# A change to a kernel

A Trainium2 kernel in raw Bass. Each change is traced through the code before it is run; then its result is given, and at the end why.

## The inputs

From the reference program:

~~~python
kernel_name = 'mk_conv_preact_d4_conv_nchw64_r2_d1e8b8'
~~~

The reference program's inputs, by name, type and shape:

~~~text
x: float32 [32, 32, 32, 32]
L0_conv_Wg: float32 [32, 8]
L0_conv_bg: float32 [8]
L0_conv_Wexp: float32 [8, 32, 32, 3, 3]
L0_conv_bexp: float32 [8, 32]
L1_conv_w_route: float32 [4, 32]
L1_conv_b_route: float32 [4]
L1_conv_w_experts: float32 [4, 32, 32, 3, 3]
L2_conv_codebook: float32 [512, 32]
L3_conv_w_grid: float32 [18, 32]
L3_conv_b_grid: float32 [18]
L3_conv_w_conv: float32 [32, 32, 3, 3]
~~~

## The kernel

This version passes the check below. Parts that the changes do not touch are left out, as marked.

~~~python
from contextlib import ExitStack
import numpy as np
import concourse.bass as bass
from concourse import mybir
ALU = mybir.AluOpType
ACT = mybir.ActivationFunctionType
AX = mybir.AxisListType
F32 = mybir.dt.float32
I32 = mybir.dt.int32
U32 = mybir.dt.uint32
BF16 = mybir.dt.bfloat16
F16 = mybir.dt.float16
B, C, H, W = 32, 32, 32, 32
PIX = H * W
IMG = 4
GROUPS = B // IMG
P = IMG * C
PS = 8
NV = H // PS + 1
PATCHES = NV * NV
# ... lines 21 to 23 left out
CUT = PS * WIN + 1
E0 = 8
HALF = 4
ROWN = NV * PS * PS
E1 = 4
G1 = W + 2
TAPS = 9
CODES = 512
CCH = CODES // 128
TILES = PIX // 128
CORN = 4
TROWS = 9 * 128
XP3 = TROWS + G1 + 2
ROW = TAPS * CORN * C
TC = TAPS * C
EPS = 1e-5
AHEAD = 3
STORED_AHEAD = 16 * (IMG + 1)
PARTS = 3
# ... lines 43 to 45 left out
def build(nc, A, out):
    ctx = ExitStack()
    with ctx:
        def sb(name, shape, dt=F32):
            return ctx.enter_context(nc.sbuf_tensor(name, shape, dt))
        def bank(name):
            return ctx.enter_context(nc.psum_tensor(name, [128, 512], F32))
        def sem(name):
            return ctx.enter_context(nc.semaphore(name))
        ident = sb("ident_sb", [128, 128])
        pick = sb("pick_sb", [IMG * E0, 2 * IMG, 128])
        sume = sb("sume_sb", [128, C])
        same = sb("same_sb", [128, 128])
        iota = sb("iota_sb", [128, CODES], F16)
# ... lines 60 to 62 left out
        bexp = sb("bexp_sb", [128, 2])
# ... lines 64 to 68 left out
        cb2 = sb("cb2", [128, CODES])
        negone = sb("negone", [C, 1])
        codes = sb("codes", [128, CCH * C])
        codes_b = sb("codes_b", [128, PARTS, CCH * C], BF16)
        wgrid = sb("wgrid", [128, IMG * 2 * TAPS])
        bgrid = sb("bgrid", [128, 2 * TAPS])
        wc = sb("wc", [128, 3, C])
        xres = sb("xres", [128, PIX])
        xfin = sb("xfin", [128, PIX])
        xlast = sb("xlast", [128, PIX])
# ... lines 79 to 83 left out
        xp0 = sb("xp0", [128, G0 * G0])
        arena = sb("arena", [128, IMG * PATCHES * CUT])
        xs0 = arena[0:3 * C, :].rearrange("p (i n s) -> p i n s", i=IMG, s=CUT)
        xs3 = arena[:, 0:2 * TROWS].rearrange("p (b n) -> p b n", b=2)
        cells = arena[:, 2 * TROWS:3 * TROWS]
        cbsq = arena[0:C, 0:CODES]
        iota_f = arena[:, CODES:2 * CODES]
        qx = arena[:, 0:PIX].rearrange("p (t c) -> p t c", c=128)
        codes_rest = arena[:, 2 * CODES:2 * CODES + CCH * C]
        rowsum = sb("rowsum", [128, G0, NV])
        lg = sb("lg", [PATCHES, 6, IMG, E0])
# ... lines 95 to 101 stand in the diff
        yb = blocks[:, NV * ROWN:2 * NV * ROWN]
        xp1 = sb("xp1", [128, G1 * G1])
        sm1 = sb("sm1", [128, 4, E1])
        mix = sb("mix", [128, TC])
        bd1 = sb("bd1", [128, TAPS, 128])
        xn2 = sb("xn2", [128, PIX])
        xs2 = sb("xs2", [128, IMG, 128])
        onehot = sb("onehot", [128, 2, CODES], BF16)
        onehot_t = sb("onehot_t", [128, 2, CODES], BF16)
        ident_b = sb("ident_b", [128, 128], BF16)
        top = sb("top", [128, 2, 8])
        code = sb("code", [128, 2, 8], U32)
        q2 = sb("q2", [128, PIX])
        xp3 = sb("xp3", [128, XP3])
# ... lines 116 to 123 left out
        w_slot = sb("w_slot", [128, TILES, TAPS * CORN])
        ring = sb("ring", [128, TILES, ROW])
        pair = sb("pair", [128, TAPS, 2, C])
        samp = sb("samp", [128, TC])
        samp_t = sb("samp_t", [128, 3, 128])
        fin = sb("fin", [128, PIX])
        P0, P1, P2, P3, P4, P5, PT, PO = [bank(f"bank{n}") for n in range(8)]
        PP = [P0, P1, P2, P3, P4]
        SCORES = [P0, P1, P3, P5]
# ... lines 133 to 135 left out
        loaded = sem("loaded")
        zeroed = sem("zeroed")
        sq_ready = sem("sq_ready")
        norms_ready = sem("norms_ready")
        x_loaded = sem("x_loaded")
        x3_ready = sem("x3_ready")
# ... lines 142 to 147 stand in the diff
        diff_ready = sem("diff_ready")
        exp_ready = sem("exp_ready")
# ... lines 150 to 153 left out
        conv0_done = sem("conv0_done")
        relu_done = sem("relu_done")
        gated = sem("gated")
        sum0_done = sem("sum0_done")
        yc_done = sem("yc_done")
# ... lines 159 to 169 left out
        score_done = sem("score_done")
        onehot_ready = sem("onehot_ready")
        turned = sem("turned")
# ... lines 173 to 185 left out
        tile_ready = sem("tile_ready")
        samp_ready = sem("samp_ready")
        samp_turned = sem("samp_turned")
        samp_sb = sem("samp_sb")
        conv3_done = sem("conv3_done")
        fin_ready = sem("fin_ready")
        stored = sem("stored")
# ... lines 193 to 210 stand in the diff
                (w0[:], A["Wexp"]), (bexp[:], A["bexp"]), (bg[:], A["bg"].partition_broadcast(PATCHES)),
            ):
                sp.dma_start(dst, src).then_inc(loaded, 16)
            sp.wait_ge(zeroed, 1)
            for i in range(IMG):
# ... lines 216 to 227 stand in the diff
                sp.sem_inc(sp_passed, 1)
                sp.dma_start(win_dram.rearrange("i (c n) s -> (i c) (n s)", c=C),
                             win.rearrange("p n s -> p (n s)")).then_inc(win_out, 16)
                sp.wait_ge(win_out, 16 * (g + 1))
                sp.sem_inc(sp_passed, 1)
                sp.wait_ge(tabled[IMG - 1], 16 * g)
                sp.sem_inc(sp_passed, 1)
                for i in range(IMG):
                    for dy in range(3):
                        n = CUT if dy == 2 else CUT - 1
# ... lines 238 to 243 stand in the diff
                    sp.dma_start(y_dram[i].rearrange("(p c) s -> c p s", c=C),
                                 yc[C * i:C * (i + 1), :].rearrange("c (p s) -> c p s", s=PS * PS)
# ... lines 246 to 253 stand in the diff
                    for q in range(CORN):
                        f = (q // 2) * G1 + q % 2
                        sp.dma_start(xs3[C * q:C * (q + 1), i % 2, :],
                                     xp3[C * i:C * (i + 1), f:f + TROWS]).then_inc(xs3_loaded[i % 2], 16)
                def write_table(i):
                    sp.wait_ge(cells_sb, 3 * (IMG * g + i + 1))
                    sp.sem_inc(sp_passed, 1)
                    if not isinstance(g, int):
                        sp.wait_ge(samp_ready, TILES * (IMG * (g - 1) + i + 1))
                        sp.sem_inc(sp_passed, 1)
                    sp.dma_start(table[i].rearrange("(n p) c -> p n c", p=128),
                                 cells.rearrange("p (n c) -> p n c", c=128)).then_inc(tabled[i], 16)
                sp.wait_ge(xn3_ready, g + 1)
                shift(0)
                shift(1)
                for i in range(IMG):
                    write_table(i)
# ... lines 271 to 287 stand in the diff
            def seen(n):
                pool.wait_ge(gathered[n % 2], 16 * TAPS * (TILES * IMG // 2 * g + n // 2 + 1))
                pool.sem_inc(tile_ready, 1)
            with pool.Fori(0, GROUPS) as g:
                for i in range(IMG):
                    pool.wait_ge(tabled[i], 16 * (g + 1))
                    for t in range(TILES):
                        n = TILES * i + t
                        pool.wait_ge(granted, IMG * TILES * g + n + 1)
                        pool.sem_inc(pool_passed, 1)
# ... lines 298 to 306 left out
        def _(act):
            for i in range(IMG):
                r = slice(C * i, C * (i + 1))
                act.dma_start(wmix[r], A["w_mix"]).then_inc(loaded, 16)
                act.dma_start(wroute[r], A["w_route"]).then_inc(loaded, 16)
            act.dma_start(broute[:], A["b_route"].partition_broadcast(128)).then_inc(loaded, 16)
            act.dma_start(cb2[0:C, :], A["codebook_t"]).then_inc(loaded, 16)
            act.dma_start(codes[:].rearrange("p (k c) -> p k c", c=C),
                          A["codebook"].rearrange("(k p) c -> p k c", p=128)).then_inc(loaded, 16)
            act.dma_start(iota_f, A["code_iota"]).then_inc(loaded, 16)
            act.dma_start(bgrid[:], A["b_grid"].partition_broadcast(128)).then_inc(loaded, 16)
# ... lines 318 to 360 stand in the diff
                    n = IMG * (TILES * g + t) + i
                    act.wait_ge(score_done, n - 3 + AHEAD)
                    act.copy(xs2[0:C, i, :], xn2[C * i:C * (i + 1), bass.ds(128 * t, 128)]
                             ).then_inc(staged2, 1)
                def turn(t, i):
                    n = IMG * (TILES * g + t) + i
                    act.wait_ge(turned, n + 1 + AHEAD)
                    act.wait_ge(q_done, n - 1 + AHEAD)
                    act.copy(onehot_t[:, i % 2, :], P2[:, :]).then_inc(turned_sb, 1)
                def codes_out(t):
                    act.wait_ge(q_done, IMG * (TILES * g + t + 1) + AHEAD)
                    act.copy(qx[:, bass.ds(t, 1), :].rearrange("p a c -> p (a c)"), P4[:, 0:128]).then_inc(qx_ready, 1)
                def body(t, first, last):
                    for i in range(IMG):
                        if i == 0:
                            stage(t, IMG - 1)
# ... lines 377 to 386 stand in the diff
                with act.Fori(1, TILES - 1) as t:
# ... lines 388 to 393 stand in the diff
                         xp3[:, 0:G1 * G1].rearrange("p (h w) -> p h w", w=G1)[:, 1:H + 1, 1:W + 1]
                         ).then_inc(flat3_ready, 1)
                def cells_copy(i):
                    for b in range(3):
                        act.wait_ge(cells_t, IMG * g + i + 1)
                        if b == 0:
                            if i > 0:
                                act.wait_ge(tabled[i - 1], 16 * (g + 1))
                            else:
                                act.wait_ge(tabled[IMG - 1], 16 * g)
                        m = 512 if b < 2 else 128
# ... lines 405 to 423 stand in the diff
                for h in range(2):
                    dve.bn_stats(stats[:, h, :], src[:, h * 512:(h + 1) * 512])
# ... lines 426 to 428 left out
                dve.tensor_scalar(ve[:], mv[:, 1:2], EPS, None, ALU.add).then_inc(var_ready, 1)
# ... lines 430 to 437 left out
                dve.drain()
                return dve.tensor_scalar(dst, src if len(dst.shape) == 2 else src.rearrange("p (h w) -> p h w", w=W),
# ... lines 440 to 467 stand in the diff
                dve.drain()
                for v in range(NV):
# ... lines 470 to 477 left out
                dve.tensor_reduce(win[:, :, WIN * WIN].rearrange("p (v h) -> p v h", h=NV),
                                  bass.AP(a.tensor, a.offset, [a.ap[0], [PS * NV, NV], [1, NV], [NV, WIN]]),
                                  AX.X, ALU.add)
# ... lines 481 to 488 stand in the diff
                dve.drain()
                dve.tensor_reduce(mx[:, 0], lg[:, 0], AX.X, ALU.max)
# ... lines 491 to 493 left out
                dve.tensor_tensor(lg[:, 1], lg[:, 0], per_image(mx[:, 0]), ALU.subtract).then_inc(diff_ready, 1)
# ... lines 495 to 506 left out
                dve.tensor_tensor(lg[:, 5], lg[:, 4], per_image(mx[:, 1]), ALU.mult).then_inc(route_ready, 1)
                dve.wait_ge(route_t, g + 1)
                dve.tensor_copy(rt_t[:], P0[0:IMG * E0, 64:64 + PATCHES]).then_inc(route_t_sb, 1)
                dve.wait_ge(route_b, g + 1)
# ... lines 511 to 529 stand in the diff
                    y = yb[:, ROWN * v:ROWN * v + PS * PS * (W // PS)].rearrange("p (h r q) -> p r h q", r=PS, q=PS)
                    dve.tensor_tensor(x, x, y, ALU.add)
# ... lines 532 to 547 left out
                for e in range(1, E1):
                    dve.drain()
                    dve.scalar_tensor_tensor(out=mix[:], in0=wmix[:, e, :], scalar=sm1[:, 0, e:e + 1], in1=mix[:],
                                             op0=ALU.mult, op1=ALU.add)
                dve.drain()
# ... lines 553 to 588 stand in the diff
                    dve.tensor_tensor(q2[:, c], PP[h][:, :], xn2[:, c], ALU.subtract)
                dve.tensor_copy(xlast[P - C:P, :], xfin[P - C:P, :]) if not isinstance(g, int) else None
# ... lines 591 to 593 left out
                dve.tensor_tensor(xfin[:], xres[:], q2[:], ALU.add).then_inc(x3_ready, 1)
                dve.drain()
                dve.wait_ge(xs3_loaded[1], 16 * CORN * IMG // 2 * g)
# ... lines 597 to 599 left out
                ht = TILES // 2
                for h in range(2):
                    for a in range(2):
# ... lines 603 to 610 stand in the diff
                                      grid[:, a:a + 1, :].broadcast_to([128, IMG, TILES * TAPS]), ALU.add)
                dve.drain()
# ... lines 613 to 638 left out
                for q in range(CORN):
                    wy = (far if q // 2 else over)[:, 1]
# ... lines 641 to 687 stand in the diff
            pe.sem_inc(score_done, AHEAD)
            pe.sem_inc(q_done, AHEAD)
            pe.sem_inc(turned, AHEAD)
            pe.sem_inc(samp_turned, AHEAD)
# ... lines 692 to 700 stand in the diff
                    m = pe.matmul(P0[0:PATCHES, E0 * i:E0 * (i + 1)], xs0[2 * C:3 * C, i, :, CUT - 1],
                                  wg[2 * C:3 * C, :], start=True, stop=True)
                m.then_inc(logit_ready, 1)
                pe.wait_ge(route_ready, 2 * g + 1)
                pe.sem_inc(pe_passed, 1)
                pe.transpose(P0[0:IMG * E0, 64:64 + PATCHES], lg[:, 5].rearrange("p i e -> p (i e)"),
                             ident[0:PATCHES, 0:PATCHES]).then_inc(route_t, 1)
# ... lines 708 to 713 left out
                pe.sem_inc(pe_passed, 1)
                def conv(v, i):
                    n = IMG * (NV * g + v) + i
                    pe.wait_ge(relu_done, 2 * (n - 1) + AHEAD)
                    for h in range(2):
                        for dx in range(3):
                            a = xs0[:, i, bass.ds(NV * v, NV), dx:CUT - 1]
                            a = bass.AP(a.tensor, a.offset, [a.ap[0], [CUT, NV], [WIN, PS], [1, PS]])
# ... lines 722 to 747 stand in the diff
                grid1 = xp1[:].rearrange("p (h w) -> p h w", w=G1)
                for h in range(2):
                    for k in range(TAPS):
                        y = H // 2 * h + k // 3
# ... lines 752 to 761 stand in the diff
                    pe.wait_ge(staged2, n + 1)
                    pe.wait_ge(onehot_ready, n - 3 + AHEAD)
                    pe.matmul(SCORES[i][:, :], xs2[:, i, :], cb2[:], start=True, stop=True).then_inc(score_done, 1)
                def turn(t, i):
                    n = IMG * (TILES * g + t) + i
                    pe.wait_ge(onehot_ready, n + 1 + AHEAD)
                    pe.wait_ge(turned_sb, n + AHEAD)
                    for c in range(CCH):
                        m = pe.matmul(P2[:, 128 * c:128 * (c + 1)], onehot[:, i % 2, 128 * c:128 * (c + 1)],
                                      ident_b[:], start=True, stop=True)
                    m.then_inc(turned, 1)
                def pick_code(t, i):
                    n = IMG * (TILES * g + t) + i
                    pe.wait_ge(turned_sb, n + 1 + AHEAD)
                    if i == 0:
                        pe.wait_ge(qx_ready, TILES * g + t)
                    for c in range(CCH):
                        for k in range(PARTS):
                            m = pe.matmul(P4[:, C * i:C * (i + 1)], onehot_t[:, i % 2, 128 * c:128 * (c + 1)],
                                          codes_b[:, k, C * c:C * (c + 1)],
                                          start=(c == 0 and k == 0), stop=(c == CCH - 1 and k == PARTS - 1))
                    m.then_inc(q_done, 1)
# ... lines 784 to 809 stand in the diff
                    n = IMG * 2 * TAPS
# ... lines 811 to 813 left out
                def table_t(i):
                    pe.wait_ge(xs3_loaded[i % 2], 16 * CORN * (IMG // 2 * g + i // 2 + 1))
                    pe.wait_ge(cells_sb, 3 * (IMG * g + i))
                    for c in range(TROWS // 128):
                        m = pe.transpose(PP[2 + c // 4][:, 128 * (c % 4):128 * (c % 4 + 1)],
                                         xs3[:, i % 2, 128 * c:128 * (c + 1)], ident[:])
# ... lines 820 to 832 stand in the diff
                    k = min(128, TC - 128 * r)
# ... lines 834 to 850 stand in the diff
    pick = np.zeros((IMG * E0, 2 * IMG, 128), f)
# ... lines 852 to 900 left out
~~~

## The check

Each version is built for the chip and then run in the instruction-level simulator with its race detector on. The run must end, and the outputs must be finite and agree with the reference within bounds. A version can fail by a data race, a semaphore race, a deadlock, NaN or inf, wrong values, a read of memory that it has not written, or a refusal by the build. The simulator fills memory that was never written with NaN and refuses most reads of bytes that still belong to an earlier tile.

## Change 1, to the kernel above

~~~diff
--- before.py
+++ after.py
@@ -95,7 +95,7 @@
         mx = sb("mx", [PATCHES, 3, IMG])
         rt_t = sb("rt_t", [IMG * E0, PATCHES])
         rtb = sb("rtb", [128, 2 * IMG, PATCHES])
-        ex0 = sb("ex0", [128, 2, 2, ROWN])
+        ex0 = sb("ex0", [128, IMG, 2, ROWN])
         blocks = sb("blocks", [128, 2 * NV * ROWN])
         win = blocks[:, 0:PATCHES * WROW].rearrange("p (n s) -> p n s", s=WROW)
         yc = blocks[:, 0:NV * ROWN]
@@ -142,6 +142,7 @@
         var_ready = sem("var_ready")
         sd_ready = sem("sd_ready")
         win_ready = sem("win_ready")
+        prepared = sem("prepared")
         win_out = sem("win_out")
         xs0_loaded = sem("xs0_loaded")
         logit_ready = sem("logit_ready")
@@ -193,18 +194,20 @@
         pe_passed, dve_passed = sem("pe_passed"), sem("dve_passed")
         pool_passed, sp_passed = sem("pool_passed"), sem("sp_passed")
         block = ctx.enter_context(nc.Block())
-        def schedule(eng, front, tile, end):
-            front(0, lambda *a: None, lambda i: None)
+        def schedule(eng, front, image_tiles):
+            front(0, None)
             with eng.Fori(0, GROUPS - 1) as g:
-                front(g + 1, lambda i, t, *a: tile(g, i, t, *a), lambda i: end(g, i))
+                front(g + 1, g)
             for i in range(IMG):
-                tile(GROUPS - 1, i, 0)
-                with eng.Fori(1, TILES) as t:
-                    tile(GROUPS - 1, i, t)
-                end(GROUPS - 1, i)
+                image_tiles(GROUPS - 1, i)
         @block.sync
         def _(sp):
             sp.sem_inc(stored, STORED_AHEAD)
+            def load_x(g):
+                sp.wait_ge(x3_ready, g)
+                sp.dma_start(xres[:], A["x"].rearrange("(g p) n -> g p n", p=P)[bass.ds(g, 1)]
+                             .rearrange("g p n -> (g p) n")).then_inc(x_loaded, 16)
+            load_x(0)
             for dst, src in (
                 (ident[:], A["ident"]), (pick[:], A["pick_expert"]), (sume[:], A["sum_experts"]),
                 (same[:], A["same_image"]), (rank[:], A["first_rank"]), (grid[:], A["grid"]),
@@ -216,12 +219,17 @@
                 r = slice(C * i, C * (i + 1))
                 sp.dma_start(wgrid[r, 2 * TAPS * i:2 * TAPS * (i + 1)], A["w_grid"]).then_inc(loaded, 16)
             sp.dma_start(wg[2 * C:3 * C, :], A["Wg"]).then_inc(loaded, 16)
-            def load_x(g):
-                sp.wait_ge(x3_ready, g)
-                sp.dma_start(xres[:], A["x"].rearrange("(g p) n -> g p n", p=P)[bass.ds(g, 1)]
-                             .rearrange("g p n -> (g p) n")).then_inc(x_loaded, 16)
-            def front(g, tile, end):
-                load_x(g)
+            def store(b, i):
+                if b is None:
+                    return
+                sp.wait_ge(fin_ready, TILES * (IMG * b + i + 1) + AHEAD)
+                sp.wait_ge(stored, 16 * (IMG * b + i) + STORED_AHEAD)
+                rows = A["out"].rearrange("(n p) m -> n p m", p=C)
+                sp.dma_start(rows[bass.ds(IMG * b + i, 1)].rearrange("n p m -> (n p) m"),
+                             fin[C * i:C * (i + 1), :]).then_inc(stored, 16)
+            def front(g, b):
+                if b is not None:
+                    load_x(g)
                 sp.wait_ge(win_ready, g + 1)
                 sp.sem_inc(sp_passed, 1)
                 sp.wait_ge(xs0_loaded, 16 * 3 * IMG * g)
@@ -238,6 +246,7 @@
                         sp.dma_start(xs0[C * dy:C * (dy + 1), i, :, 0:n],
                                      win_dram[i].rearrange("(p c) s -> c p s", c=C)[:, :, dy * WIN:dy * WIN + n]
                                      ).then_inc(xs0_loaded, 16)
+                store(b, 0)
                 sp.wait_ge(yc_done, NV * (g + 1) + AHEAD)
                 sp.wait_ge(y_in, 16 * g)
                 for i in range(IMG):
@@ -246,8 +255,7 @@
                                  ).then_inc(y_out, 16)
                 sp.wait_ge(y_out, 16 * IMG * (g + 1))
                 sp.dma_start(yb[:], y_dram.rearrange("i (c n) s -> (i c) (n s)", c=C)).then_inc(y_in, 16)
-                end(0)
-                end(1)
+                store(b, 1)
                 def shift(i):
                     if i >= 2:
                         sp.wait_ge(cells_t, IMG * g + i - 1)
@@ -271,17 +279,9 @@
                     if i + 2 < IMG:
                         shift(i + 2)
                     if i == 0:
-                        end(2)
-                end(3)
-            def tile(g, i, t):
-                pass
-            def end(g, i):
-                sp.wait_ge(fin_ready, TILES * (IMG * g + i + 1) + AHEAD)
-                sp.wait_ge(stored, 16 * (IMG * g + i) + STORED_AHEAD)
-                rows = A["out"].rearrange("(n p) m -> n p m", p=C)
-                sp.dma_start(rows[bass.ds(IMG * g + i, 1)].rearrange("n p m -> (n p) m"),
-                             fin[C * i:C * (i + 1), :]).then_inc(stored, 16)
-            schedule(sp, front, tile, end)
+                        store(b, 2)
+                store(b, 3)
+            schedule(sp, front, store)
             sp.wait_ge(stored, 16 * B + STORED_AHEAD)
         @block.gpsimd
         def _(pool):
@@ -318,43 +318,47 @@
             for r in range(3):
                 n = min(128, TC - 128 * r)
                 act.dma_start(wc[0:n, r, :], A["w_conv"][128 * r:128 * r + n, :]).then_inc(loaded, 16)
-            act.wait_ge(loaded, LOADS)
             act.sem_inc(relu_done, AHEAD)
             act.sem_inc(turned_sb, AHEAD)
             act.sem_inc(yc_done, AHEAD)
             def root(g, n):
                 act.wait_ge(var_ready, 4 * g + n + 1)
                 act.activation(sd[:], ve[:], ACT.Sqrt).then_inc(sd_ready, 1)
-            def front(g, tile, end):
-                tile(0, 0)
+            def front(g, b):
+                tiles(b, 0, 0, 1)
                 root(g, 0)
-                tile(0, 1)
-                tile(0, 2)
+                if b is None:
+                    act.wait_ge(loaded, LOADS)
+                tiles(b, 0, 1, 6)
                 act.wait_ge(diff_ready, g + 1)
                 act.activation(lg[:, 2], lg[:, 1], ACT.Exp).then_inc(exp_ready, 1)
-                def row(v):
-                    for i in range(IMG):
-                        n = IMG * (NV * g + v) + i
-                        for h in range(2):
-                            act.wait_ge(conv0_done, 2 * n + h + 1)
-                            if h == 0:
-                                act.wait_ge(sum0_done, n - 1 + AHEAD)
-                            act.activation(ex0[:, i % 2, h, :], PP[2 * (i % 2) + h][:, 0:ROWN], ACT.Relu,
-                                           bias=bexp[:, h:h + 1]).then_inc(relu_done, 1)
-                        if i == 1:
-                            tile(0, v + 3)
-                    act.wait_ge(sum0_done, IMG * (NV * g + v + 1) + AHEAD)
-                    act.wait_ge(win_out, 16 * (g + 1))
+                def relu(v, i):
+                    n = IMG * (NV * g + v) + i
+                    for h in range(2):
+                        act.wait_ge(conv0_done, 2 * n + h + 1)
+                        act.activation(ex0[:, i, h, :], PP[2 * (i % 2) + h][:, 0:ROWN], ACT.Relu,
+                                       bias=bexp[:, h:h + 1]).then_inc(relu_done, 1)
+                def sums(v):
+                    act.wait_ge(sum0_done, NV * g + v + 1 + AHEAD)
                     act.copy(yc[:, bass.ds(v * ROWN, ROWN)], P4[:, 0:ROWN]).then_inc(yc_done, 1)
-                with act.Fori(0, NV) as v:
-                    row(v)
-                for t in range(TILES // 2):
-                    tile(1, t)
+                def row(v, i, t):
+                    relu(v, 0)
+                    relu(v, 1)
+                    tiles(b, i, t, t + 1)
+                    relu(v, 2)
+                    tiles(b, i, t + 1, t + 2)
+                    relu(v, 3)
+                row(0, 0, 6)
+                act.wait_ge(win_out, 16 * (g + 1))
+                with act.Fori(1, NV) as v:
+                    sums(v - 1)
+                    row(v, 1, 2 * v - 2)
+                sums(NV - 1)
+                tiles(b, 2, 0, 3)
                 root(g, 1)
                 act.wait_ge(z_ready, g + 1)
                 act.activation(sm1[:, 2, :], sm1[:, 1, :], ACT.Exp, scale=-1.0).then_inc(ez_ready, 1)
-                for t in range(TILES // 2, TILES):
-                    tile(1, t)
+                tiles(b, 2, 3, 7)
                 root(g, 2)
                 act.wait_ge(xn2_ready, g + 1)
                 def stage(t, i):
@@ -377,10 +381,8 @@
                         elif not last:
                             stage(t + 1, i - 1)
                         turn(t, i)
-                        if i == 1:
-                            tile(2, t)
-                            if not first:
-                                codes_out(t - 1)
+                        if i == 1 and not first:
+                            codes_out(t - 1)
                 for i in range(IMG - 1):
                     stage(0, i)
                 body(0, True, False)
@@ -388,6 +390,7 @@
                     body(t, False, False)
                 body(TILES - 1, False, True)
                 codes_out(TILES - 1)
+                tiles(b, 2, 7, 8)
                 root(g, 3)
                 act.wait_ge(xn3_ready, g + 1)
                 act.copy(xn2[:].rearrange("p (h w) -> p h w", w=W),
@@ -405,19 +408,25 @@
                         act.copy(cells[:, 512 * b:512 * b + m], PP[2 + b][:, 0:m]).then_inc(cells_sb, 1)
                 cells_copy(0)
                 cells_copy(1)
-                for t in range(TILES):
-                    tile(3, t)
-                    if t in (2, 5):
-                        cells_copy(2 if t == 2 else 3)
-            def tile(g, i, t):
-                n = TILES * (IMG * g + i) + t
+                tiles(b, 3, 0, 3)
+                cells_copy(2)
+                tiles(b, 3, 3, 6)
+                cells_copy(3)
+                tiles(b, 3, 6, 8)
+            def copy_samples(b, i, t):
+                n = TILES * (IMG * b + i) + t
                 act.wait_ge(samp_turned, n + 1 + AHEAD)
                 act.wait_ge(conv3_done, n + AHEAD)
                 act.copy(samp_t[:, 0:2, :], PT[:, 0:256].rearrange("p (r n) -> p r n", r=2)).then_inc(samp_sb, 1)
                 act.copy(samp_t[0:C, 2, :], PT[0:C, 256:384]).then_inc(samp_sb, 1)
-            def end(g, i):
-                pass
-            schedule(act, front, tile, end)
+            def tiles(b, i, first, end):
+                if b is not None:
+                    for t in range(end - first if isinstance(first, int) else 1):
+                        copy_samples(b, i, first + t)
+            def image_tiles(b, i):
+                with act.Fori(0, TILES) as t:
+                    copy_samples(b, i, t)
+            schedule(act, front, image_tiles)
         @block.vector
         def _(dve):
             def norm(g, n, src, dst):
@@ -440,28 +449,33 @@
                                          mv[:, 0:1], nr[:, 3:4], ALU.subtract, ALU.mult)
             dve.sem_inc(onehot_ready, AHEAD)
             dve.sem_inc(fin_ready, AHEAD)
-            for t in (wgrid[:], xp0[:], xp1[:], xp3[:], bd1[:], xs2[:], cb2[C:2 * C, :], cb2[2 * C:, :]):
-                dve.memset(t, 0.0)
-            dve.drain()
-            dve.memset(xs2[C:C + 1, :, :], 1.0)
-            dve.memset(negone[:], -1.0)
+            dve.memset(wgrid[:], 0.0)
+            dve.memset(xp0[:], 0.0)
             dve.drain()
             dve.sem_inc(zeroed, 1)
-            dve.wait_ge(loaded, LOADS)
-            dve.tensor_copy(iota[:], iota_f)
-            dve.tensor_copy(ident_b[:], ident[:])
-            for k in range(PARTS):
-                dve.tensor_copy(codes_b[:, k, :], codes[:] if k == 0 else codes_rest)
-                dve.drain()
-                if k < PARTS - 1:
-                    dve.tensor_tensor(codes_rest, codes[:] if k == 0 else codes_rest, codes_b[:, k, :], ALU.subtract)
+            def prepare():
+                for t in (xp1[:], xp3[:], bd1[:], xs2[:], cb2[C:2 * C, :], cb2[2 * C:, :]):
+                    dve.memset(t, 0.0)
+                dve.drain()
+                dve.memset(xs2[C:C + 1, :, :], 1.0)
+                dve.memset(negone[:], -1.0)
+                dve.wait_ge(loaded, LOADS)
+                dve.tensor_copy(iota[:], iota_f)
+                dve.tensor_copy(ident_b[:], ident[:])
+                for k in range(PARTS):
+                    dve.tensor_copy(codes_b[:, k, :], codes[:] if k == 0 else codes_rest)
                     dve.drain()
-            dve.tensor_tensor(cbsq, cb2[0:C, :], cb2[0:C, :], ALU.mult).then_inc(sq_ready, 1)
-            dve.wait_ge(norms_ready, 1)
-            dve.tensor_copy(cb2[C:C + 1, :], P0[C:C + 1, :])
-            dve.tensor_scalar(cb2[0:C, :], cb2[0:C, :], 2.0, None, ALU.mult)
-            def front(g, tile, end):
-                tile(0, 0)
+                    if k < PARTS - 1:
+                        dve.tensor_tensor(codes_rest, codes[:] if k == 0 else codes_rest, codes_b[:, k, :],
+                                          ALU.subtract)
+                        dve.drain()
+                dve.tensor_tensor(cbsq, cb2[0:C, :], cb2[0:C, :], ALU.mult).then_inc(sq_ready, 1)
+                dve.wait_ge(norms_ready, 1)
+                dve.tensor_copy(cb2[C:C + 1, :], P0[C:C + 1, :])
+                dve.tensor_scalar(cb2[0:C, :], cb2[0:C, :], 2.0, None, ALU.mult)
+            def front(g, b):
+                clear(b, 0)
+                tiles(b, 0, 0, 1)
                 dve.wait_ge(x_loaded, 16 * (g + 1))
                 grid0 = xp0[:].rearrange("p (h w) -> p h w", w=G0)
                 norm(g, 0, xres[:], grid0[:, 1:H + 1, 1:W + 1])
@@ -481,8 +495,11 @@
                 dve.drain()
                 dve.tensor_scalar(win[:, :, WIN * WIN], win[:, :, WIN * WIN], 1.0 / (WIN * WIN), None, ALU.mult
                                   ).then_inc(win_ready, 1)
-                tile(0, 1)
-                tile(0, 2)
+                if b is None:
+                    prepare()
+                    dve.drain()
+                    dve.sem_inc(prepared, 1)
+                tiles(b, 0, 1, 6)
                 dve.wait_ge(logit_ready, g + 1)
                 dve.tensor_tensor(lg[:, 0], P0[0:PATCHES, 0:IMG * E0].rearrange("p (i e) -> p i e", i=IMG),
                                   bg[:], ALU.add)
@@ -511,19 +528,27 @@
                 dve.tensor_copy(rtb[:], P1[:, 0:2 * IMG * PATCHES].rearrange("p (k n) -> p k n", n=PATCHES)
                                 ).then_inc(route_ready, 1)
                 dve.drain()
-                with dve.Fori(0, NV) as v:
-                    tile(0, v + 3, "samples")
-                    for i in range(IMG):
-                        n = IMG * (NV * g + v) + i
-                        dve.wait_ge(relu_done, 2 * (n + 1) + AHEAD)
-                        e = ex0[:, i % 2].rearrange("p h (n s) -> p h n s", s=PS * PS)
-                        r = rtb[:, 2 * i:2 * i + 2, bass.ds(NV * v, NV)].unsqueeze(3)
-                        dve.tensor_tensor(e, e, r.broadcast_to([128, 2, NV, PS * PS]), ALU.mult
-                                          ).then_inc(gated, 1)
-                    tile(0, v + 3, "sum")
-                end(0)
-                for t in range(TILES // 2):
-                    tile(1, t)
+                def gate(v, i):
+                    n = IMG * (NV * g + v) + i
+                    dve.wait_ge(relu_done, 2 * (n + 1) + AHEAD)
+                    e = ex0[:, i].rearrange("p h (n s) -> p h n s", s=PS * PS)
+                    r = rtb[:, 2 * i:2 * i + 2, bass.ds(NV * v, NV)].unsqueeze(3)
+                    dve.tensor_tensor(e, e, r.broadcast_to([128, 2, NV, PS * PS]), ALU.mult).then_inc(gated, 1)
+                def row(v, i, t):
+                    samples(b, i, t)
+                    gate(v, 0)
+                    gate(v, 1)
+                    samples(b, i, t + 1)
+                    gate(v, 2)
+                    residual(b, i, t)
+                    gate(v, 3)
+                    residual(b, i, t + 1)
+                row(0, 0, 6)
+                clear(b, 1)
+                with dve.Fori(1, NV) as v:
+                    row(v, 1, 2 * v - 2)
+                clear(b, 2)
+                tiles(b, 2, 0, 3)
                 dve.wait_ge(y_in, 16 * (g + 1))
                 for v in range(H // PS):
                     x = xres[:, PS * W * v:PS * W * (v + 1)].rearrange("p (r h q) -> p r h q", r=PS, q=PS)
@@ -553,36 +578,32 @@
                 for i in range(IMG):
                     r = slice(C * i, C * (i + 1))
                     dve.tensor_copy(bd1[r, :, r], mix[r, :].rearrange("p (k o) -> p k o", o=C)).then_inc(bd_ready, 1)
-                for t in range(TILES // 2, TILES):
-                    tile(1, t)
+                tiles(b, 2, 3, 7)
                 for h in range(2):
                     dve.wait_ge(conv1_done, 2 * g + h + 1)
                     x = xres[:, 512 * h:512 * (h + 1)]
                     dve.tensor_tensor(x, x, PP[1 + h][:, :], ALU.add).then_inc(x2_ready, 1)
-                end(1)
                 dve.drain()
                 dve.wait_ge(off_done, g)
                 norm(g, 2, xres[:], xn2[:]).then_inc(xn2_ready, 1)
-                def unit(t, i):
+                def pair_of_units(t, i):
                     n = IMG * (TILES * g + t) + i
-                    dve.wait_ge(score_done, n + 1 + AHEAD)
-                    dve.sem_inc(dve_passed, 1)
-                    dve.max(top[:, i % 2, :], SCORES[i][:, :])
+                    for j in range(2):
+                        dve.wait_ge(score_done, n + j + 1 + AHEAD)
+                        dve.sem_inc(dve_passed, 1)
+                        dve.max(top[:, j, :], SCORES[i + j][:, :])
                     dve.drain()
-                    dve.max_index(code[:, i % 2, :], top[:, i % 2, :], SCORES[i][:, :])
+                    for j in range(2):
+                        dve.max_index(code[:, j, :], top[:, j, :], SCORES[i + j][:, :])
                     dve.drain()
-                    dve.wait_ge(turned, n - 1 + AHEAD)
-                    dve.tensor_scalar(onehot[:, i % 2, :], iota[:], code[:, i % 2, 0:1], None, ALU.is_equal
-                                      ).then_inc(onehot_ready, 1)
-                def units(t):
-                    tile(2, t, "samples")
-                    for i in range(IMG):
-                        unit(t, i)
-                    tile(2, t, "sum")
-                units(0)
-                with dve.Fori(1, TILES) as t:
-                    units(t)
-                end(2)
+                    for j in range(2):
+                        dve.wait_ge(turned, n + j - 1 + AHEAD)
+                        dve.tensor_scalar(onehot[:, j, :], iota[:], code[:, j, 0:1], None, ALU.is_equal
+                                          ).then_inc(onehot_ready, 1)
+                with dve.Fori(0, TILES) as t:
+                    pair_of_units(t, 0)
+                    pair_of_units(t, 2)
+                tiles(b, 2, 7, 8)
                 for h in range(2):
                     c = slice(512 * h, 512 * (h + 1))
                     dve.wait_ge(qx_turned, 2 * g + h + 1)
@@ -603,8 +624,8 @@
                         src = PP[h][:, 0:ht * IMG * 2 * TAPS].rearrange(
                             "p (t i k a) -> p a i t k", t=ht, i=IMG, a=2)[:, a]
                         dst = pos[:, a].rearrange("p i (t k) -> p i t k", k=TAPS)[:, :, ht * h:ht * (h + 1), :]
-                        b = bgrid[:].rearrange("p (k a) -> p a k", a=2)[:, a].unsqueeze(1).unsqueeze(1)
-                        dve.tensor_tensor(dst, src, b.broadcast_to([128, IMG, ht, TAPS]), ALU.add)
+                        bias = bgrid[:].rearrange("p (k a) -> p a k", a=2)[:, a].unsqueeze(1).unsqueeze(1)
+                        dve.tensor_tensor(dst, src, bias.broadcast_to([128, IMG, ht, TAPS]), ALU.add)
                 dve.drain()
                 for a in range(2):
                     dve.tensor_tensor(pos[:, a], pos[:, a],
@@ -641,47 +662,58 @@
                     wx = (far if q % 2 else over)[:, 0]
                     dve.tensor_tensor(wq[:].rearrange("p i t (k q) -> p (i t k) q", q=CORN)[:, :, q], wx, wy, ALU.mult)
                 dve.drain()
-                if isinstance(g, int):
+                if b is None:
                     for t in range(TILES):
                         stage_slot(0, t)
-                for t in range(TILES):
-                    tile(3, t)
-                end(3)
+                clear(b, 3)
+                tiles(b, 3, 0, TILES)
             def stage_slot(i, t):
                 dve.tensor_copy(w_slot[:, bass.ds(t, 1), :], wq[:, i, bass.ds(t, 1), :])
                 dve.tensor_scalar(idx_slot[:, bass.ds(t, 1), :], idx[:, i, bass.ds(t, 1), :], float(G1 + 1), None,
                                   ALU.add).then_inc(granted, 1)
-            def residual(g, i, t):
-                dve.wait_ge(conv3_done, TILES * (IMG * g + i) + t + 1 + AHEAD)
-                src = xlast if i == IMG - 1 and not isinstance(g, int) else xfin
+            def clear(b, i):
+                if b is not None:
+                    dve.wait_ge(stored, 16 * (IMG * (b - 1) + i + 1) + STORED_AHEAD)
+                    dve.sem_inc(dve_passed, 1)
+            def residual(b, i, t):
+                if b is None:
+                    return
+                dve.wait_ge(conv3_done, TILES * (IMG * b + i) + t + 1 + AHEAD)
+                src = xlast if i == IMG - 1 and not isinstance(b, int) else xfin
                 r = slice(C * i, C * (i + 1))
                 dve.tensor_tensor(fin[r, bass.ds(128 * t, 128)], src[r, bass.ds(128 * t, 128)], PO[r, 0:128],
                                   ALU.add).then_inc(fin_ready, 1)
-            def tile(g, i, t, part="both"):
-                if part != "sum":
-                    n = TILES * (IMG * g + i) + t
-                    dve.wait_ge(tile_ready, n + 1)
-                    s = ring[:, bass.ds(t, 1), :].rearrange("p a (n c) -> p (a n) c", c=C)
-                    w = w_slot[:, bass.ds(t, 1), :].rearrange("p a n -> p (a n)").unsqueeze(2)
-                    dve.tensor_tensor(s, s, w.broadcast_to([128, TAPS * CORN, C]), ALU.mult)
-                    dve.drain()
-                    s = ring[:, bass.ds(t, 1), :].rearrange("p a (k y n) -> p (a k) y n", k=TAPS, y=2)
-                    dve.tensor_tensor(pair[:].rearrange("p k x c -> p k (x c)"), s[:, :, 0], s[:, :, 1], ALU.add)
-                    dve.drain()
-                    if not (isinstance(g, int) and i == IMG - 1):
-                        stage_slot((i + 1) % IMG, t)
-                    dve.wait_ge(samp_turned, n + AHEAD)
-                    dve.tensor_tensor(samp[:].rearrange("p (k c) -> p k c", c=C), pair[:, :, 0], pair[:, :, 1],
-                                      ALU.add).then_inc(samp_ready, 1)
-                if part != "samples":
-                    if isinstance(t, int) and t == 0:
-                        dve.wait_ge(stored, 16 * (IMG * (g - 1) + i + 1) + STORED_AHEAD)
-                        dve.sem_inc(dve_passed, 1)
-                    else:
-                        residual(g, i, t - 1)
-            def end(g, i):
-                residual(g, i, TILES - 1)
-            schedule(dve, front, tile, end)
+            def samples(b, i, t):
+                if b is None:
+                    return
+                n = TILES * (IMG * b + i) + t
+                dve.wait_ge(tile_ready, n + 1)
+                s = ring[:, bass.ds(t, 1), :].rearrange("p a (n c) -> p (a n) c", c=C)
+                w = w_slot[:, bass.ds(t, 1), :].rearrange("p a n -> p (a n)").unsqueeze(2)
+                dve.tensor_tensor(s, s, w.broadcast_to([128, TAPS * CORN, C]), ALU.mult)
+                dve.drain()
+                s = ring[:, bass.ds(t, 1), :].rearrange("p a (k y n) -> p (a k) y n", k=TAPS, y=2)
+                dve.tensor_tensor(pair[:].rearrange("p k x c -> p k (x c)"), s[:, :, 0], s[:, :, 1], ALU.add)
+                dve.drain()
+                if not (isinstance(b, int) and i == IMG - 1):
+                    stage_slot((i + 1) % IMG, t)
+                dve.wait_ge(samp_turned, n + AHEAD)
+                dve.tensor_tensor(samp[:].rearrange("p (k c) -> p k c", c=C), pair[:, :, 0], pair[:, :, 1],
+                                  ALU.add).then_inc(samp_ready, 1)
+            def tiles(b, i, first, end):
+                for t in range(first, end):
+                    samples(b, i, t)
+                    if t > first:
+                        residual(b, i, t - 1)
+                residual(b, i, end - 1)
+            def image_tiles(b, i):
+                clear(b, i)
+                samples(b, i, 0)
+                with dve.Fori(1, TILES) as t:
+                    samples(b, i, t)
+                    residual(b, i, t - 1)
+                residual(b, i, TILES - 1)
+            schedule(dve, front, image_tiles)
         @block.tensor
         def _(pe):
             pe.sem_inc(sum0_done, AHEAD)
@@ -692,9 +724,12 @@
             pe.sem_inc(conv3_done, AHEAD)
             pe.wait_ge(sq_ready, 1)
             pe.matmul(P0[C:C + 1, :], negone[:], cbsq, start=True, stop=True).then_inc(norms_ready, 1)
-            def front(g, tile, end):
-                for t in range(3):
-                    tile(0, t)
+            def front(g, b):
+                tiles(b, 0, 0, 1)
+                tiles(b, 0, 1, 6)
+                if b is None:
+                    pe.wait_ge(prepared, 1)
+                    pe.sem_inc(pe_passed, 1)
                 pe.wait_ge(xs0_loaded, 16 * 3 * IMG * (g + 1))
                 pe.sem_inc(pe_passed, 1)
                 for i in range(IMG):
@@ -722,26 +757,30 @@
                             m = pe.matmul(PP[2 * (i % 2) + h][:, 0:ROWN], w0[:, dx, h, :], a,
                                           start=(dx == 0), stop=(dx == 2))
                         m.then_inc(conv0_done, 1)
-                def add_up(v, i):
-                    n = IMG * (NV * g + v) + i
-                    pe.wait_ge(gated, n + 1)
-                    if i == 0:
-                        pe.wait_ge(yc_done, NV * g + v + AHEAD)
+                def add_up(v):
+                    pe.wait_ge(gated, IMG * (NV * g + v + 1))
+                    pe.wait_ge(yc_done, NV * g + v + AHEAD)
                     for h in range(2):
-                        m = pe.matmul(P4[C * i:C * (i + 1), 0:ROWN], sume[:], ex0[:, i % 2, h, :],
-                                      start=(h == 0), stop=(h == 1))
+                        for i in range(IMG):
+                            m = pe.matmul(P4[C * i:C * (i + 1), 0:ROWN], sume[:], ex0[:, i, h, :],
+                                          start=(h == 0), stop=(h == 1))
                     m.then_inc(sum0_done, 1)
-                with pe.Fori(0, NV) as v:
-                    for i in range(IMG):
-                        conv(v, i)
-                        if i:
-                            add_up(v, i - 1)
-                        if i == 1:
-                            tile(0, v + 3)
-                    add_up(v, IMG - 1)
-                end(0)
-                for t in range(TILES // 2):
-                    tile(1, t)
+                def row(v, i, t):
+                    conv(v, 0)
+                    if not isinstance(v, int):
+                        add_up(v - 1)
+                    conv(v, 1)
+                    turn_samples(b, i, t)
+                    conv(v, 2)
+                    convolve(b, i, t)
+                    turn_samples(b, i, t + 1)
+                    conv(v, 3)
+                    convolve(b, i, t + 1)
+                row(0, 0, 6)
+                with pe.Fori(1, NV) as v:
+                    row(v, 1, 2 * v - 2)
+                add_up(NV - 1)
+                tiles(b, 2, 0, 3)
                 pe.wait_ge(pooled, g + 1)
                 pe.matmul(P0[:, 0:E1], same[:], sm1[:, 3, :], start=True, stop=True).then_inc(rlog_ready, 1)
                 pe.wait_ge(bd_ready, IMG * (g + 1))
@@ -752,10 +791,13 @@
                         m = pe.matmul(PP[1 + h][:, :], bd1[:, k, :], grid1[:, y:y + H // 2, k % 3:k % 3 + W],
                                       start=(k == 0), stop=(k == TAPS - 1))
                         if k == TAPS // 2:
-                            tile(1, TILES // 2 + 2 * h)
+                            if h:
+                                convolve(b, 2, 4)
+                            turn_samples(b, 2, 3 + 2 * h)
                     m.then_inc(conv1_done, 1)
-                    tile(1, TILES // 2 + 2 * h + 1)
-                end(1)
+                    convolve(b, 2, 3 + 2 * h)
+                    turn_samples(b, 2, 4 + 2 * h)
+                convolve(b, 2, 6)
                 pe.wait_ge(x2_ready, 2 * (g + 1))
                 def scores(t, i):
                     n = IMG * (TILES * g + t) + i
@@ -784,26 +826,23 @@
                 def body(t, first):
                     for i in range(IMG):
                         scores(t, i)
-                        if i >= 2 or not first:
-                            turn(t if i >= 2 else t - 1, (i - 2) % IMG)
-                        if i >= 3 or not first:
-                            pick_code(t if i >= 3 else t - 1, (i - 3) % IMG)
-                        if i == 1:
-                            tile(2, t)
+                        if i == 3 or not first:
+                            turn(t if i == 3 else t - 1, (i - 3) % IMG)
+                        if not first:
+                            pick_code(t - 1, i)
                 body(0, True)
                 with pe.Fori(1, TILES) as t:
                     body(t, False)
-                turn(TILES - 1, IMG - 2)
-                pick_code(TILES - 1, IMG - 3)
-                turn(TILES - 1, IMG - 1)
-                pick_code(TILES - 1, IMG - 2)
-                pick_code(TILES - 1, IMG - 1)
+                for i in range(IMG):
+                    if i < IMG - 1:
+                        turn(TILES - 1, i + 1)
+                    pick_code(TILES - 1, i)
                 pe.wait_ge(qx_ready, TILES * (g + 1))
                 for t in range(TILES):
                     m = pe.transpose(PP[t // 4][:, 128 * (t % 4):128 * (t % 4 + 1)], qx[:, t, :], ident[:])
                     if t % 4 == 3:
                         m.then_inc(qx_turned, 1)
-                end(2)
+                tiles(b, 2, 7, 8)
                 pe.wait_ge(flat3_ready, g + 1)
                 ht = TILES // 2
                 for t in range(TILES):
@@ -820,13 +859,15 @@
                     m.then_inc(cells_t, 1)
                 table_t(0)
                 table_t(1)
-                for t in range(TILES):
-                    tile(3, t)
-                    if t in (2, 5):
-                        table_t(2 if t == 2 else 3)
-                end(3)
-            def convolve(g, i, t):
-                n = TILES * (IMG * g + i) + t
+                tiles(b, 3, 0, 3)
+                table_t(2)
+                tiles(b, 3, 3, 6)
+                table_t(3)
+                tiles(b, 3, 6, 8)
+            def convolve(b, i, t):
+                if b is None:
+                    return
+                n = TILES * (IMG * b + i) + t
                 pe.wait_ge(samp_sb, 2 * (n + 1))
                 pe.wait_ge(fin_ready, n + AHEAD)
                 for r in range(3):
@@ -834,17 +875,27 @@
                     m = pe.matmul(PO[C * i:C * (i + 1), 0:128], wc[0:k, r, :], samp_t[0:k, r, :],
                                   start=(r == 0), stop=(r == 2))
                 m.then_inc(conv3_done, 1)
-            def tile(g, i, t):
-                if not (isinstance(t, int) and t == 0):
-                    convolve(g, i, t - 1)
-                pe.wait_ge(samp_ready, TILES * (IMG * g + i) + t + 1)
+            def turn_samples(b, i, t):
+                if b is None:
+                    return
+                pe.wait_ge(samp_ready, TILES * (IMG * b + i) + t + 1)
                 for r in range(3):
                     k = min(128, TC - 128 * r)
                     m = pe.transpose(PT[0:k, 128 * r:128 * (r + 1)], samp[:, 128 * r:128 * r + k], ident[:])
                 m.then_inc(samp_turned, 1)
-            def end(g, i):
-                convolve(g, i, TILES - 1)
-            schedule(pe, front, tile, end)
+            def tiles(b, i, first, end):
+                for t in range(first, end):
+                    if t > first:
+                        convolve(b, i, t - 1)
+                    turn_samples(b, i, t)
+                convolve(b, i, end - 1)
+            def image_tiles(b, i):
+                turn_samples(b, i, 0)
+                with pe.Fori(1, TILES) as t:
+                    convolve(b, i, t - 1)
+                    turn_samples(b, i, t)
+                convolve(b, i, TILES - 1)
+            schedule(pe, front, image_tiles)
 LOADS = 16 * (10 + IMG + 2 * IMG + 5 + 3)
 def constants():
     f = np.float32
~~~

### Trace

1. Inventory in diff order.
 - `ex0` grows from `[128, 2, 2, ROWN]` to `[128, IMG, 2, ROWN]`. ROWN = 5*64 = 320, so it grows by 5120 B a partition.
 - New semaphore `prepared`.
 - `schedule` now passes a back group `b` (None for group 0). The last group goes through `image_tiles`.
 - SP: `load_x(0)` moves ahead of the constant loads. `end` becomes `store(b, i)`, and `store(b, 0)` sits after the `xs0` loads.
 - ACT: `wait_ge(loaded, LOADS)` moves into front(0). Row loop: `relu`, `sums`, `tiles`; `ex0[:, i]`, P0..P3, P4, `yc`.
 - DVE: the setup is split. Only `wgrid` and `xp0` are cleared first; the rest becomes `prepare()`, called after `win_ready`. It touches `iota_f`, `codes_rest`, `cbsq`, P0 and `cb2`.
 - DVE: `gate`, `pair_of_units`, `clear`, `samples`, `residual`; the bias variable is renamed.
 - PE: waits on `prepared`; `add_up(v)` once a row into P4; later `turn` and `pick_code`; `tiles`, `image_tiles`.

2. Space. 5120 B is added, but several allocations stand in left-out lines, so the total cannot be formed. Nothing printed shows an overflow.

3. `load_x(0)` waits `x3_ready >= 0` and writes `xres`, which has no earlier user. The DVE waits `x_loaded >= 16` before `norm`. The later `load_x(g)` waits `x3_ready >= g` as before. Clean.

4. Does ACT read a constant before its moved wait? Before it stand `tiles(None, ...)`, which is empty, and `root(0, 0)`, which reads `ve` with a Sqrt. `bexp` is read in `relu`, after the wait. This move is covered.

5. Can start-up deadlock? PE first waits `sq_ready`, which the DVE raises inside `prepare()`, after `x_loaded`, `sd_ready` and `win_ready`. Those come from the SP DMA, ACT `root` and the DVE; no printed line makes them depend on PE. PE then raises `norms_ready`, the DVE finishes, drains and raises `prepared` to 1, and PE passes. ACT issued its loads before `root`, so `loaded` can reach LOADS. No cycle.

6. Which bytes does `prepare()` use? `cbsq = arena[0:C, 0:CODES]` is columns 0..511 of partitions 0..31. `iota_f` is columns 512..1023 of all partitions. `codes_rest` is columns 1024..1151 of all partitions. They share storage with `xs0 = arena[0:3 * C, :]`. With WIN = PS+2 = 10 (inferred from the halo; the definition is left out), CUT = 81, and image 0 alone takes 25*81 = 2025 columns, over all three aliases. Any WIN of at least PS gives image 0 at least 25*65 = 1625 columns, so the overlap does not hang on that inference.

7. Who orders the first `xs0` write after `prepare()`? For g = 0 the SP path is:
 - `sp.wait_ge(win_ready, g + 1)`, that is 1
 - `sp.wait_ge(xs0_loaded, 16 * 3 * IMG * g)`, that is 0
 - store `win` to `win_dram`, then `sp.wait_ge(win_out, 16)`
 - `sp.wait_ge(tabled[IMG - 1], 16 * g)`, that is 0
 - `sp.dma_start(xs0[C * dy:C * (dy + 1), i, :, 0:n], ...)`

 None of these names `prepared`, `sq_ready`, `norms_ready` or `loaded`. Before the change the whole preparation preceded `win_ready` on the DVE queue, so that wait covered it. Now `.then_inc(win_ready, 1)` comes first and `prepare()` follows.

8. Could some other wait cover it? `prepared` is waited on only by PE. PE's wait holds back PE's reads of `xs0`, not the SP DMA that writes them. `zeroed` follows only the two memsets. So these pairs have no order:
 - the SP write of `xs0` against the DVE `tensor_copy(iota[:], iota_f)` on partitions 0..95;
 - against the DVE writes and reads of `codes_rest`;
 - against the DVE write of `cbsq` and the PE matmul that reads it;
 - against the ACT-issued load `act.dma_start(iota_f, A["code_iota"])`, since SP never waits on `loaded`.

 By the Trainium skill's DMA page, issuing queues share the same engines and only a completion semaphore orders dependent DMAs. In values, `xs0` could be left with codebook residue, or `iota` with window data. The missing edge exists on every schedule.

9. Gating rows. ACT `relu(v, i)` overwrites `ex0[:, i]`; `sums(v - 1)` first waits `sum0_done >= NV*g + v + AHEAD`, so for v = 1 row 0 is summed. PE issues conv(1,0), waiting for relu count 2*3 = 6 past the offset, then `add_up(0)`, waiting `gated >= 4`. conv(1,1) waits for 8, the last relus of row 0. At v = 4 the same counts shift by 16 gates; `add_up(NV - 1)` and `sums(NV - 1)` close the group. No deadlock here.

10. `add_up` opens four groups in P4 with h outermost. Each output is one 32-partition quadrant. The Trainium skill's PSUM page clears has_written bits per bank and quadrant, so the four `start` flags do not disturb each other.

11. Tiles for a back group. Image 0: tile 0, tiles 1..5, row(0, 0, 6) gives 6 and 7. Image 1: 2v-2 and 2v-1 for v = 1..4 give 0..7. Image 2: 0..2, 3..6, 7. Image 3: 0..7. Eight each, and PE's interleaved calls for image 2 also give 3..6. `clear(b, i)` precedes the first residual of each image and `store` waits for eight residuals. The counts agree.

12. Codebook pairs. DVE pair (0,1) needs scores 1 and 2; PE issues four scores first. turn(0,1) comes after scores(1,0), staged by ACT before its own turn 1. PE's turn 2 needs onehot 3, whose DVE wait needs one turned unit, already done. pick n-2 precedes turn n, so `onehot_t` is free. The last trip ends with turns 1..3 and picks 0..3. No hang.

13. Weighing. Rows, tiles and pairs hold their counts. The fault met first is at group 0: `xs0` DMA writes into `arena` are unordered with `prepare()` and with the load of `iota_f`. Wrong values would only follow from that same conflict. The forecast is a reported data race on `arena`.

Verdict before the run: it fails with a data race (chance of passing: 4 in 100).

### Result

The version failed with a data race.

~~~text
RaceCondition: Single-core race (core 0)
WRITE(arena) without proper synchronization with prior op READ(arena) which is DVE instruction #28, but this WRITE is only synchronized with DVE instructions through #19. The current op is SDMA packets on HWDGE queue of SP (qSPDynamicHW) engines 0,1,2,3,4,5,6,7,8,9,10,11,12,13,14,15 (#16 on engine 0).
Prior Instruction I-2430 : DVE TensorCopy wait:S[loaded]>=480 out=[dt.float16@iota_sb_set:[[512, 128], [1, 512]]] in=[dt.float32@arena_set+512:[[8100, 128], [1, 512]]] 
Current Instruction I-79 :  SP DMACopy out=[dt.float32@arena_set:[[8100, 32], [81, 25], [1, 80]]] in=[dt.float32@windows_set:[[101, 32], [3232, 25], [1, 80]]] queue=qSPDynamicHW mode=Copy oob_is_err=True cce_op=AluOpType.bypass single_packet=False ant_dge_precooked=True  update:S[xs0_loaded]+=16
~~~

## Trying a fix

Steps 7 and 8 found this: SP's I-79 writes `xs0` from arena column 0, unordered with DVE #28 (I-2430), which reads `iota_f` at +512 inside `prepare()`. SP must wait for `prepared`, which also covers `codes_rest`, `cbsq` and the `iota_f` load.

~~~diff
--- before.py
+++ after.py
@@ -239,4 +239,7 @@
                 sp.wait_ge(win_out, 16 * (g + 1))
                 sp.sem_inc(sp_passed, 1)
+                if b is None:
+                    sp.wait_ge(prepared, 1)
+                    sp.sem_inc(sp_passed, 1)
                 sp.wait_ge(tabled[IMG - 1], 16 * g)
                 sp.sem_inc(sp_passed, 1)
~~~

`prepared` follows the drain, DVE's wait for `loaded` and its wait for `norms_ready`, so every arena access of the preparation precedes `xs0`. SP has issued its constant loads and the `win` store by then, and PE needs no `xs0` before `prepared`; no cycle forms. One increment meets one count, so nothing can race on it. The remaining risk is a second fault in the new row, tile or pair schedules, which the early race hid. Chance of passing: 80 in 100.

The patched version passed the check.

The run confirms that waiting for `prepared` removes the race and lets the new rows, tiles and pairs pass; the patched version was not run on a chip. The patch cures the fault. It gives up the overlap of group 0's first `xs0` loads with `prepare()`; scratch storage outside `arena` would be the other place to mend. The run did not test the added `sp.sem_inc(sp_passed, 1)` alone.

## Why change 1 failed

The deciding rule comes from the code and the message: a write and another queue's access to the same bytes need an order between them, given here by a wait. Before the change the preparation preceded `win_ready` on the DVE queue, and SP's wait for it protected `arena`. The Trainium skill's architecture page calls unsynced concurrent access a real hazard. A chip could therefore get window data in `iota` or damaged codes; not run.

The trace in hindsight. The trace's forecast was right. Steps 6 to 8 decided it, and step 8 lists the pair that the check reported.

One number is false. Step 9 says "At v = 4 the same counts shift by 16 gates". The `gated` wait goes from 4 at v = 1 to 16 at v = 4, a shift of 12; the conclusion there stands.

Step 6 inferred CUT = 81 from a left-out definition; the message's `[81, 25]` and row length 8100 = 4 * 25 * 81 confirm it. Step 2 left the space total open; the version reached the simulator, so the larger `ex0` fitted. The failed run does not settle steps 9 to 12; the patched version passed with those loops unchanged.

To carry over. When set-up work moves behind a semaphore increment that used to follow it, list every buffer the work touches, through all aliased views, and check that every other engine or DMA that is meant to come later, and that writes those bytes or reads bytes the work writes, is still ordered after the work, for example by a wait for something raised after it.
